# A change to a kernel

A Trainium2 kernel in raw Bass. Each change is traced through the code before it is run; then its result is given, and at the end why.

## The inputs

From the reference program:

~~~python
kernel_name = 'mk_prb_d1_jaxref_r4_8826d1'
_drawn_inputs = setup_inputs
def setup_inputs(seed: int=0):
    np.random.seed(seed)
    _w = jnp.asarray
    def _L0_attn_setup():
        import jax, jax.numpy as jnp
        import numpy as np
        DT_RANK = 64
        D_STATE = 16
        DIM_INNER = 256
        IN_FEATURES = 256
        def _combine(c1, c2):
            a1, b1 = c1
            a2, b2 = c2
            return (a1 * a2, a2 * b1 + b2)
        key = jax.random.key(seed)
        ks = jax.random.split(key, 4)
        B, L = (4, 512)
        x = jax.random.normal(ks[0], (B, L, IN_FEATURES), dtype=jnp.float32)
        W_deltaBC = jax.random.normal(ks[1], (DT_RANK + 2 * D_STATE, IN_FEATURES), dtype=jnp.float32) / np.sqrt(IN_FEATURES)
        W_dt = jax.random.normal(ks[2], (DIM_INNER, DT_RANK), dtype=jnp.float32) / np.sqrt(DT_RANK)
        b_dt = jax.random.normal(ks[3], (DIM_INNER,), dtype=jnp.float32) * 0.01
        A_log = jnp.log(jnp.tile(jnp.arange(1, D_STATE + 1, dtype=jnp.float32), (DIM_INNER, 1)))
        D_param = jnp.ones((DIM_INNER,), dtype=jnp.float32)
        return {'x': x, 'W_deltaBC': W_deltaBC, 'W_dt': W_dt, 'b_dt': b_dt, 'A_log': A_log, 'D_param': D_param}
    _L0_attn_in = _L0_attn_setup()
    def _L0_ffn_setup():
        import jax, jax.numpy as jnp
        import numpy as np
        B, S, H, E, K, F = (4, 512, 256, 8, 128, 1024)
        key = jax.random.key(seed)
        k0, k1, k2, k3 = jax.random.split(key, 4)
        sc = lambda d: 1.0 / np.sqrt(d).astype(np.float32)
        return {'x': jax.random.normal(k0, (B, S, H), jnp.float32), 'Wg': jax.random.normal(k1, (E, H), jnp.float32) * sc(H), 'W1': jax.random.normal(k2, (E, H, F), jnp.float32) * sc(H), 'b1': jnp.zeros((E, F), jnp.float32), 'W2': jax.random.normal(k3, (E, F, H), jnp.float32) * sc(F), 'b2': jnp.zeros((E, H), jnp.float32)}
    _L0_ffn_in = _L0_ffn_setup()
    _d = {'L0_attn_x': _L0_attn_in['x'], 'L0_attn_W_deltaBC': _L0_attn_in['W_deltaBC'], 'L0_attn_W_dt': _L0_attn_in['W_dt'], 'L0_attn_b_dt': _L0_attn_in['b_dt'], 'L0_attn_A_log': _L0_attn_in['A_log'], 'L0_attn_D_param': _L0_attn_in['D_param'], 'L0_ffn_Wg': _L0_ffn_in['Wg'], 'L0_ffn_W1': _L0_ffn_in['W1'], 'L0_ffn_b1': _L0_ffn_in['b1'], 'L0_ffn_W2': _L0_ffn_in['W2'], 'L0_ffn_b2': _L0_ffn_in['b2']}
    _x0 = _d['L0_attn_x']
    _d['L0_attn_x'] = jax.random.normal(jax.random.fold_in(jax.random.key(seed), 1), (32, 512, 256), dtype=_x0.dtype)
    del _x0
    return _d
def setup_inputs(seed=0):
    import zlib
    import numpy as np
    out = dict(_drawn_inputs(seed))
    spreads = {'L0_attn_D_param': (1.0, 0.2), 'L0_ffn_b1': (0.0, 0.8), 'L0_ffn_b2': (0.0, 0.764)}
    factors = {'L0_attn_b_dt': 8.0}
    for name, (base, spread) in spreads.items():
        noise = np.random.default_rng([zlib.crc32(name.encode()), seed]).standard_normal(out[name].shape)
        drawn = base * np.exp(spread * noise) if base else spread * noise
        out[name] = jnp.asarray(drawn.astype(out[name].dtype))
    for name, factor in factors.items():
        out[name] = (out[name] * factor).astype(out[name].dtype)
    return out
~~~

## The kernel

This version passes the check below. Parts that the changes do not touch are left out, as marked.

~~~python
import numpy as np
import concourse.bass as bass
from concourse import mybir
from contextlib import ExitStack
F32 = mybir.dt.float32
BF16 = mybir.dt.bfloat16
F32R = mybir.dt.float32r
U32 = mybir.dt.uint32
I32 = mybir.dt.int32
ALU = mybir.AluOpType
ACT = mybir.ActivationFunctionType
AX = mybir.AxisListType
P = 128
NB, T, D = 32, 512, 256
R, N = 64, 16
# ... lines 16 to 21 stand in the diff
SLOTS = 4
STEPS = N // SLOTS
BODY = 4
BU = BODY * SLOTS
NJ = NB // BODY
NU = NB * SLOTS
LATE = 6
EPS = 1e-5
GATE = 4
ROWS = 2 * GATE
# ... lines 32 to 35 left out
def wait(eng, sem, value):
    if not (isinstance(value, int) and value <= 0):
        eng.wait_ge(sem, value)
def there(index, count):
    return not isinstance(index, int) or 0 <= index < count
def build(nc, x, wdbc, wdt, bdt, alog, dpar, wg, w1, b1, w2, b2, out):
    ctx = ExitStack()
    with ctx:
        def sb(name, shape, dt=F32):
            return ctx.enter_context(nc.sbuf_tensor(name, shape, dt))
        def bank(name):
            return ctx.enter_context(nc.psum_tensor(name, [P, 512], F32))
# ... lines 48 to 54 stand in the diff
        xn_tiles = xn_rows.rearrange("(b p c) d -> b p c d", p=P, c=TC)
        w1_tiles = w1.rearrange("e (c p) f -> e p c f", p=P)
        w2_tiles = w2.rearrange("e (c p) d -> e p c d", p=P)
        ident = sb("ident", [P, P])
        pick = sb("pick", [3 * 2 * N, 2 * N], BF16)
# ... lines 60 to 71 stand in the diff
        w2_sb = sb("w2_sb", [P, 2, FC, D])
        decay = sb("decay", [P, 2, STEPS, HC, T])
        xnt = sb("xnt", [P, 2, HC, T])
        xr = sb("xr", [P, TC, D])
        delta = sb("delta", [P, 2, HC, T])
        du = sb("du", [P, 2, HC, T])
        skip = sb("skip", [P, HC, T])
        c_all = sb("c_all", [P, 2, STEPS, T])
        prod = sb("prod", [P, 4, HC, T])
# ... lines 81 to 91 stand in the diff
        hid = sb("hid", [P, 2, FC, UT])
        og = sb("og", [P, 2, UB, D])
# ... lines 94 to 97 left out
        xno = c_all[:, :, :, :].rearrange("p a b t -> p (a b t)").rearrange("p (r c d) -> p r c d", r=4, c=TC)
        xtr = delta[:, :, :, :]
        hflat = hid[:, :, :, :].rearrange("p a f t -> p (a f t)")
        at = [0]
        def small(*shape):
            n = int(np.prod(shape))
            at[0] += n
            t = hflat[:, at[0] - n:at[0]]
            return t.rearrange("p (a b) -> p a b", a=shape[0]) if len(shape) == 2 else t.rearrange(
                "p (a b c) -> p a b c", a=shape[0], b=shape[1])
        probs = small(TC, NB, E)
        stats, mv = small(4, TC, 6), small(4, TC, 2)
# ... lines 110 to 118 stand in the diff
        row_f = sb("row_f", [P, 2])
        b2_f = prod[0:E, 1, 0, 0:D]
        b2_hi, b2_mid, b2_lo = (prod[0:E, 1, 1, i * D // 2:(i + 1) * D // 2].bitcast(BF16) for i in range(3))
        bank_b = bank("bank_b")
        bank_t = bank("bank_t")
        bank_x = ctx.enter_context(nc.psum_tensor("bank_x", [P, 2, HC * T], F32))
        bank_lw = ctx.enter_context(nc.psum_tensor("bank_l", [P, 2, T], F32))
        bank_l = [bank_lw[:, 0, :], bank_lw[:, 1, :]]
        tr_banks = [bank_lw[:, :, :], bank_x[:, 0].rearrange("p (c t) -> p c t", c=HC)]
        picks_bank = [bank_l[0], bank_x[:, 1, 0:T]]
        lg_banks = [bank_x[:, 1, 0:T], bank_x[:, 1, T:2 * T]]
        params_in = sem("params_in")
        b1_in = sem("b1_in")
        ident_made = sem("ident_made")
        pick_made = sem("pick_made")
# ... lines 134 to 140 stand in the diff
        b2_moved = sem("b2_moved")
        x_in = [sem(f"x_in{i}") for i in range(8)]
# ... lines 143 to 149 left out
        xn_done = sem("xn_done")
        last_chunk = sem("last_chunk")
# ... lines 152 to 158 stand in the diff
        lexp_done = sem("lexp_done")
        lnorm = sem("lnorm")
# ... lines 161 to 163 left out
        round_op = sem("round_op")
        picks = sem("picks")
        picks_tr = sem("picks_tr")
        picks_done = sem("picks_done")
# ... lines 168 to 182 stand in the diff
        delta_done = sem("delta_done")
        du_done = sem("du_done")
# ... lines 185 to 191 stand in the diff
        prod_done = sem("prod_done")
        sum_done = sem("sum_done")
# ... lines 194 to 202 left out
        gelu_done = sem("gelu_done")
# ... lines 204 to 208 left out
        def expert_of(u):
            return u // 8 % E
        def y_slot(b):
            return 1 if b == NB - 1 else 3
        def through(emit, count):
            for j in range(count + 1):
# ... lines 215 to 217 left out
        def _(sp):
            def held(sem, value):
                wait(sp, sem, value)
            def load_w1(e, par, free):
                held(up_done, free)
                sp.dma_start(w1_sb[:, par], w1_tiles[e]).then_inc(w1_in[par], 16)
# ... lines 224 to 229 stand in the diff
                    if b == NB:
                        load_w1(0, 0, 0)
                    if there(b, NB):
                        held(xn_done, b - 7)
                        held(last_chunk, b - 7)
                        sp.dma_start(xin[:, r], x_tiles[b]).then_inc(x_in[r], 16)
                    if there(b - 7, NB):
# ... lines 237 to 242 stand in the diff
            through(rows, NB // ROWS)
            held(b2_step, 5)
# ... lines 245 to 250 stand in the diff
                sp.dma_start(xr[:], xn_tiles[b]).then_inc(xr_in, 16)
            load_rows(2)
            def residual(part):
                rows = slice(part * UB, part * UB + UB)
# ... lines 255 to 285 stand in the diff
                for k in range(BU):
                    m, sl = k // SLOTS, k % SLOTS
                    u, b = j * BU + k, j * BODY + m
                    if not there(b, NB):
# ... lines 290 to 301 stand in the diff
                        continue
                    if j == 0:
                        for part in (0, 1):
                            residual(HALF // UB + 2 * m + part)
                    if m == 0:
                        load_w1((j * 2 + 1) % E, 1, j * BU * 4)
                        load_w2((j * 2 + 1) % E, 1, j * BU)
                    if m == 2 and there(j + 1, NJ):
                        load_w1((j * 2 + 2) % E, 0, (j * BU + BU // 2) * 4)
                        load_w2((j * 2 + 2) % E, 0, j * BU + BU // 2)
            through(main, NJ)
            held(y_added, 16 * NB)
            for par in range(2):
                for i in range(UB):
                    held(scattered[par][i], 16 * NU // 2)
        @block.gpsimd
        def _(pool):
            nc.gpsimd.memset(ident[:], 0.0).then_inc(ident_made, 1)
            nc.gpsimd.memset(neg_half[:], -0.5).then_inc(consts_set, 1)
            pool.wait_ge(ident_made, 1)
            nc.gpsimd.affine_select(out=ident[:], in_=ident[:], compare_op=ALU.not_equal, fill=1.0, base=0,
# ... lines 323 to 325 left out
            for part in range(3):
                pool.wait_ge(pick_made, part + 1)
# ... lines 328 to 336 stand in the diff
                        wait(pool, rows_out[i4], (b - 1) // 4 * 16)
                        wait(pool, xn_tr, b - 4)
# ... lines 339 to 343 left out
                        wait(pool, xn_done, b - 3)
                        nc.gpsimd.tensor_tensor(rstd[:, r % 4], vare[:, r % 4], neg_half[:], ALU.pow).then_inc(rstd_done, 1)
# ... lines 346 to 360 stand in the diff
                for i in range(UB):
                    pool.indirect_dma_start(
# ... lines 363 to 367 left out
                nc.gpsimd.tensor_tensor(delta[:, par], delta[:, par], zabs[:], ALU.add).then_inc(delta_done, 1)
            def take_du(nb, par, loaded):
# ... lines 370 to 382 stand in the diff
                wait(pool, scattered[w % 2][c], w // 2 * 16)
                if batch_of(w, c) in y_before:
# ... lines 385 to 398 left out
            def main(j):
                for k in range(BU):
                    m, sl = k // SLOTS, k % SLOTS
# ... lines 402 to 406 left out
                    for i in range(STEPS):
                        n = sl * STEPS + i
                        s = b * N + n
                        if there(b, NB):
                            pool.wait_ge(prod_done, s + 1)
                            if n == 0:
                                pool.wait_ge(skip_done, b + 1)
                                wait(pool, y_tr, b * 2 - 2)
                                first = skip[:]
                            else:
                                pool.wait_ge(sum_done, s)
                                first = ysum[:, m % 2]
                            nc.gpsimd.tensor_tensor(ysum[:, m % 2], first, prod[:, i], ALU.add).then_inc(sum_done, 1)
                        if sl == 3 and i == 0 and there(b, NB) and there(b + 1, NB):
# ... lines 421 to 430 stand in the diff
                        if i in (1, 2) and there(u - 1, NU) and u < NU:
                            scatter(u - 1, i - 1)
# ... lines 433 to 439 left out
                        if i == 0 and u == NU:
                            add_y(NB - 1, NU)
# ... lines 442 to 452 stand in the diff
                    g, gq = q * 2 + r // GATE, r // GATE % 2
# ... lines 454 to 459 stand in the diff
                    if there(b - 1, NB):
                        i4 = (r - 1) % 4
# ... lines 462 to 468 left out
                    if there(b - 2, NB):
                        par = r % 2
                        act.wait_ge(xn_tr, b - 1)
                        if b in (4, 5):
# ... lines 473 to 499 stand in the diff
                wait(act, du_done, nb - 2)
                wait(act, decay_done, (nb - 2) * 2 * N)
                nc.scalar.activation(zabs[:, dt], bank_t[:], ACT.Abs, bias=bdt_sb[:, dt:dt + 1]).then_inc(z_taken, 1)
                nc.scalar.activation(delta[:, par, dt], bank_t[:], ACT.Relu, bias=bdt_sb[:, dt:dt + 1]).then_inc(z_taken, 1)
# ... lines 504 to 509 left out
            def skip_term(par, loaded, used):
                act.wait_ge(xnt_in[par], loaded)
                wait(act, sum_done, used)
                for dt in range(HC):
                    i = nc.scalar.activation(skip[:, dt], xnt[:, par, dt], ACT.Copy, scale=dpar_sb[:, dt:dt + 1])
                i.then_inc(skip_done, 1)
            def decays(par, dpar_, sl, free, nb, steps):
                act.wait_ge(delta_done, nb)
                wait(act, scan_done, free)
                for i in steps:
                    n = sl * STEPS + i
                    for dt in range(HC):
                        nc.scalar.activation(decay[:, par, i, dt, 1:T], delta[:, dpar_, dt, 1:T], ACT.Exp,
                                             scale=a_sb[:, dt, n:n + 1]).then_inc(decay_done, 1)
            def gelus(u, k, pair):
# ... lines 525 to 527 left out
                for f in (2 * pair, 2 * pair + 1):
                    nc.scalar.activation(hid[:, k % 2, f], bank_l[(pair + k) % 2][:, (f % 2) * UT:(f % 2 + 1) * UT],
                                         ACT.Gelu_apprx_tanh, bias=b1_all[:, expert_of(u) * FC + f:expert_of(u) * FC + f + 1]).then_inc(gelu_done, 1)
            def take_xr(b, par, dt):
                act.wait_ge(xr_tr, (b - 2) * HC + dt + 1)
# ... lines 533 to 539 stand in the diff
                wait(act, up_done, used)
                nc.scalar.copy(ext[:, k % 2], bank_t[:].rearrange("p (c t) -> p c t", c=HC)).then_inc(ext_done, 1)
# ... lines 542 to 549 left out
            act.wait_ge(probs_tr, 2)
            nc.scalar.copy(work[:, 1], bank_l[1][:]).then_inc(work_in, 1)
# ... lines 552 to 559 stand in the diff
            softplus_ln(1)
            take_ext(0, 1, 0)
            act.wait_ge(zero_set, 1)
            decays(0, 0, 0, 0, 1, range(STEPS))
            act.wait_ge(b1_in, 16)
# ... lines 565 to 570 stand in the diff
                    u, b = j * BU + k, j * BODY + m
                    v = u + 1
                    if there(v - 2, NU) and v - 2 < NU - 1:
                        scale_og(v - 2)
                    for pair in range(FC // 2):
# ... lines 576 to 581 left out
                        if pair == 1 and sl == 3 and there(b, NB) and there(b + 1, NB):
                            skip_term((m + 1) % 2, (j * 2 + (m + 1) // 2 + 1) * 16, b * N + 1)
# ... lines 584 to 589 left out
                    if sl == 3 and there(u, NU):
                        decays(k % 2, m % 2, sl, u * 4 - 4, b + 1, range(STEPS - 1, STEPS))
                    if there(u + 1, NU):
                        nd = ((k + 1) // SLOTS) % 2
                        decays((k + 1) % 2, nd, (sl + 1) % SLOTS, u * 4, b + (2 if sl == 3 else 1),
                               range(STEPS - 1 if sl == 2 else STEPS))
# ... lines 596 to 605 stand in the diff
                    if v == NU:
                        scale_og(NU - 1)
# ... lines 608 to 611 left out
                        nc.scalar.activation(warm[:], bdt_sb[:, 0:1], ACT.Gelu_apprx_tanh)
            through(main, NJ)
# ... lines 614 to 620 stand in the diff
            dve.wait_ge(row_made, 2)
            nc.vector.tensor_copy(row_f[:, 0:1], row_i[:, 1:2]).then_inc(row_made, 1)
            dve.wait_ge(row_made, 3)
            nc.vector.tensor_scalar(row_f[:, 1:2], row_f[:, 0:1], float(HALF * T), None, ALU.add).then_inc(row_made, 1)
# ... lines 625 to 636 left out
            def parameters():
                dve.wait_ge(params_in, 16 * 7)
                nc.vector.tensor_copy(b2_hi, b2_f).then_inc(b2_step, 1)
                dve.wait_ge(b2_step, 1)
                nc.vector.tensor_tensor(b2_f, b2_f, b2_hi, ALU.subtract).then_inc(b2_step, 1)
                dve.wait_ge(b2_step, 2)
                nc.vector.tensor_copy(b2_mid, b2_f).then_inc(b2_step, 1)
                dve.wait_ge(b2_step, 3)
# ... lines 645 to 654 stand in the diff
                    i4 = r % 4
                    g, gp = q * 2 + r // GATE, (r // GATE + 1) % 2
                    gq = 1 - gp
# ... lines 658 to 667 stand in the diff
                    if second:
                        dve.wait_ge(lexp_done, g - 1)
# ... lines 670 to 674 left out
                    if first:
                        dve.wait_ge(lmax_done, g - 1)
                        nc.vector.tensor_tensor(lsh[:, gq], lg, lmax[:, gq].unsqueeze(2).broadcast_to([P, TC * GATE, E]),
                                                ALU.subtract).then_inc(lsh_done, 1)
# ... lines 679 to 691 left out
                    if second:
                        dve.wait_ge(lnorm, g * 2 - 2)
                        nc.vector.tensor_tensor(probs[:, :, bass.ds(g * GATE - 2 * GATE, GATE), :],
                                                lexp[:, gq].rearrange("p (c b) e -> p c b e", c=TC),
                                                lrec[:, gq].rearrange("p (c b) -> p c b", c=TC).unsqueeze(3).broadcast_to([P, TC, GATE, E]),
# ... lines 697 to 706 left out
            def multiply_b(s, par, b):
                dve.wait_ge(b_ready, s + 1)
                dve.wait_ge(du_done, b + 1)
                wait(dve, prod_done, s - 1)
                nc.vector.tensor_tensor(bank_x[:, s % 2].rearrange("p (c t) -> p c t", c=HC), du[:, par],
                                        bank_b[:][:, None, :].broadcast_to([P, HC, T]), ALU.mult).then_inc(bx_done, 1)
# ... lines 713 to 716 left out
            def picks_out(half):
                dve.wait_ge(picks_tr, half + 1)
                for dst, part in ((idx_all, 0), (gate_all, 1)):
                    nc.vector.tensor_copy(dst[:, half * P:(half + 1) * P].rearrange("p (e b) -> p b e", e=E),
                                          picks_bank[half][:, part * P:(part + 1) * P].rearrange("p (b e) -> p b e", e=E)
                                          ).then_inc(picks_done, 1)
            dve.wait_ge(a_exp, 1)
            nc.vector.tensor_scalar(a_sb[:], a_sb[:], -1.0, None, ALU.mult).then_inc(a_made, 1)
# ... lines 725 to 741 left out
            def main(j):
                for k in range(BU):
                    m, sl = k // SLOTS, k % SLOTS
# ... lines 745 to 748 left out
                    for i in range(STEPS):
                        n = sl * STEPS + i
                        s = b * N + n
# ... lines 752 to 755 left out
                        if there(s + 1, NB * N):
                            multiply_b(s + 1, par if n < N - 1 else 1 - par, b if n < N - 1 else b + 1)
# ... lines 758 to 761 left out
                        nc.vector.tensor_tensor(prod[:, i], bank_x[:, s % 2].rearrange("p (c t) -> p c t", c=HC),
                                                c_all[:, u % 2, i][:, None, :].broadcast_to([P, HC, T]),
# ... lines 764 to 766 left out
        def _(pe):
            pe.wait_ge(ident_made, 2)
            def probs_lines(half, bank_, groups):
                pe.wait_ge(probs_done, groups)
                for c in range(TC):
                    i = nc.tensor.transpose(bank_[:, c * P:(c + 1) * P],
                                            probs[:, c, half * HALF:(half + 1) * HALF, :].rearrange("p b e -> p (b e)"), ident[:])
                i.then_inc(probs_tr, 1)
            def rows(q):
                for r in range(ROWS):
                    b = q * ROWS + r
                    par = r % 2
                    if b == TURN0:
                        probs_lines(0, bank_b, HALF // GATE)
                    if there(b, NB):
# ... lines 782 to 784 left out
                        for hc in range(HC):
                            for c in range(TC):
                                i = nc.tensor.transpose(tr_banks[par][:, hc, :].rearrange("p (r c) -> p c r", c=TC)[:, c],
# ... lines 788 to 822 stand in the diff
                wait(pe, ext_done, taken)
                for i in range(UB):
                    for hc in range(HC):
                        o = nc.tensor.transpose(bank_t[:, hc * UT + i * K:hc * UT + (i + 1) * K],
                                                ex[:, k % 2, i, hc * P:(hc + 1) * P], ident[:])
                o.then_inc(ex_tr, 1)
            def turn_rows(b, dt):
                pe.wait_ge(xr_in, (b - 1) * 16)
                for c in range(TC):
                    o = nc.tensor.transpose(bank_t[:].rearrange("p (r c) -> p c r", c=TC)[:, c], xr[:, c, dt * P:(dt + 1) * P], ident[:])
                o.then_inc(xr_tr, 1)
            def y_rows(par, half):
                for c in (2 * half, 2 * half + 1):
                    for dt in range(HC):
                        o = nc.tensor.transpose(bank_t[:, (c % 2) * D + dt * P:(c % 2) * D + (dt + 1) * P],
                                                ysum[:, par, dt, :].rearrange("p (r c) -> p c r", c=TC)[:, c], ident[:])
                o.then_inc(y_tr, 1)
            def spread_b(s, n, par):
# ... lines 841 to 850 stand in the diff
            def picks_lines(half):
                pe.wait_ge(picks, half + 1)
                nc.tensor.transpose(picks_bank[half][:, 0:P], idx_f[:, half], ident[:])
# ... lines 854 to 866 stand in the diff
            def up(v, q):
                e2 = v // 8 % 2
# ... lines 869 to 880 left out
                for f in (2 * q, 2 * q + 1):
                    for hc in range(HC):
                        i = nc.tensor.matmul(bank_l[(q + v) % 2][:, (f % 2) * UT:(f % 2 + 1) * UT],
                                             w1_sb[:, e2, hc, f * P:(f + 1) * P], ext[:, v % 2, hc],
                                             start=(hc == 0), stop=(hc == HC - 1))
                i.then_inc(up_done, 1)
            for q in range(FC // 2):
# ... lines 888 to 890 left out
            def main(j):
                for k in range(BU):
                    m, sl = k // SLOTS, k % SLOTS
                    u, b = j * BU + k, j * BODY + m
                    v = u + 1
                    for q in range(2 * STEPS):
                        s = u * STEPS + q // 2
                        n = sl * STEPS + q // 2
# ... lines 899 to 905 stand in the diff
                            expand(b + 2, 1)
                        if q == 0 and 0 < b < NB and sl == y_slot(b):
                            pe.wait_ge(sum_done, b * N)
                            y_rows((m - 1) % 2, 0)
# ... lines 910 to 925 stand in the diff
                                pe.wait_ge(yrow_done, b * 2 - 1)
                            if sl == 0 and there(b - 2, NB):
# ... lines 928 to 932 left out
                        if 0 <= dq < 4 and there(v - 1, NU):
# ... lines 934 to 946 left out
                            for f in range(4 * (dq % 2), 4 * (dq % 2) + 4):
                                i = nc.tensor.matmul(o, hid[:, w % 2, f, c * K:(c + 1) * K], w2_sb[:, w_par, f],
                                                     start=False, stop=(f == FC - 1 and c == UB - 1))
                            if dq == 3:
                                i.then_inc(down_done, 1)
                        if q == LATE:
# ... lines 953 to 960 stand in the diff
                                if not there(v + 1, NU):
                                    pe.wait_ge(yrow_done, b * 2 - 1)
                                y_rows((m - 1) % 2, 1)
                        if q in (5, 6) and u == NU:
                            pe.wait_ge(yrow_done, NB * 2 - 7 + q)
                            pe.wait_ge(sum_done, NB * N)
                            y_rows((NB - 1) % 2, q - 5)
            through(main, NJ)
_NAMES = ["x", "wdbc", "wdt", "bdt", "alog", "dpar", "wg", "w1", "b1", "w2", "b2"]
def kernel(**inputs):
# ... lines 971 to 973 left out
    laid = {
        "x": g["L0_attn_x"],
        "wdbc": g["L0_attn_W_deltaBC"].T,
        "wdt": g["L0_attn_W_dt"].T,
        "bdt": g["L0_attn_b_dt"].reshape(HC, P).T,
        "alog": g["L0_attn_A_log"].reshape(HC, P, N).transpose(1, 0, 2),
        "dpar": g["L0_attn_D_param"].reshape(HC, P).T,
        "wg": g["L0_ffn_Wg"].T,
        "w1": g["L0_ffn_W1"],
        "b1": g["L0_ffn_b1"].reshape(E, FC, P).transpose(2, 0, 1).reshape(P, E * FC),
        "w2": g["L0_ffn_W2"],
        "b2": g["L0_ffn_b2"],
# ... lines 986 to 988 left out
    for name in _NAMES:
        a = np.ascontiguousarray(laid[name])
        arrays[f"in_{name}"] = a
        args.append(nc.dram_tensor(f"in_{name}", a.shape, mybir.dt.from_np(a.dtype), kind="ExternalInput").ap())
    out = nc.dram_tensor("out_0", (NB, T, D), F32, kind="ExternalOutput").ap()
# ... lines 994 to 996 left out
~~~

## The check

Each version is built for the chip and then run in the instruction-level simulator with its race detector on. The run must end, and the outputs must be finite and agree with the reference within bounds. A version can fail by a data race, a semaphore race, a deadlock, NaN or inf, wrong values, a read of memory that it has not written, or a refusal by the build. The simulator fills memory that was never written with NaN and refuses most reads of bytes that still belong to an earlier tile.

## Change 1, to the kernel above

~~~diff
--- before.py
+++ after.py
@@ -16,6 +16,9 @@
 E, K, F = 8, 128, 1024
 TC, HC, FC = T // P, D // P, F // P
 BC = R + 2 * N
+PJ = E + BC
+SPLIT = P // N
+NG = NB // SPLIT
 HALF = NB // 2
 UB = 2
 UT = UB * K
@@ -48,7 +51,8 @@
         def sem(name):
             return ctx.enter_context(nc.semaphore(name))
         xn_rows = nc.dram_tensor("xn_rows", [NB * T, D], F32, kind="Internal").ap()
-        c_rows = nc.dram_tensor("c_rows", [NB, N, T], F32, kind="Internal").ap()
+        bc_rows = nc.dram_tensor("bc_rows", [NB, BC, T], F32, kind="Internal").ap()
+        b_rows = nc.dram_tensor("b_rows", [3, NB * N, T], BF16, kind="Internal").ap()
         x_tiles = x.rearrange("b (p c) d -> b p c d", p=P)
         out_rows = out.rearrange("b t d -> (b t) d")
         out_tiles = out.rearrange("b (p c) d -> b p c d", p=P)
@@ -60,12 +64,11 @@
         ones3 = sb("ones3", [3, P], BF16)
         neg_half = sb("neg_half", [P, TC])
         warm = sb("warm", [P, 1])
-        wdbc_sb = sb("wdbc_sb", [P, HC, BC])
+        wpj_sb = sb("wpj_sb", [P, HC, PJ])
         wdt_sb = sb("wdt_sb", [R, D])
         bdt_sb = sb("bdt_sb", [P, HC])
         a_sb = sb("a_sb", [P, HC, N])
         dpar_sb = sb("dpar_sb", [P, HC])
-        wg_sb = sb("wg_sb", [P, HC, E])
         b1_all = sb("b1_all", [P, E * FC])
         b2_all = sb("b2_all", [3, E * D], BF16)
         w1_sb = sb("w1_sb", [P, 2, HC, F])
@@ -81,11 +84,8 @@
         ysum = sb("ysum", [P, 2, HC, T])
         zabs = sb("zabs", [P, HC, T])
         yrow = sb("yrow", [P, 2, TC, D])
-        bc_all = sb("bc_all", [BC, T])
-        bc_hi = sb("bc_hi", [P, T], BF16)
-        bc_mid = sb("bc_mid", [P, T], BF16)
-        bc_lo = sb("bc_lo", [P, T], BF16)
-        bc_rest = sb("bc_rest", [P, T])
+        rank = sb("rank", [R, T])
+        b_parts = sb("b_parts", [P, 3, 2, T], BF16)
         bcs = sb("bcs", [3 * 2 * N, 2, T], BF16)
         ex = sb("ex", [P, 2, UB, D])
         ext = sb("ext", [P, 2, HC, UT])
@@ -110,9 +110,9 @@
         lsh, lexp = small(2, TC * GATE, E), small(2, TC * GATE, E)
         vare, rstd, shift = (small(4, TC) for _ in range(3))
         lmax, lsum, lrec = (small(2, TC * GATE) for _ in range(3))
-        wg_wide = small(HC * GATE, GATE * E)
-        lgt = small(1, T)[0:GATE * E, 0]
         work = prod[:, 0, :, :]
+        proj = prod[0:PJ, 2:4, :, :].rearrange("p a b t -> p (a b) t")
+        b_whole = ysum[:, :, :, :].rearrange("p a b t -> p (a b) t")
         vals, idx_f = small(2, K), small(2, K)
         idx_u = small(2, K).bitcast(U32)
         row_i = sb("row_i", [P, 2], I32)
@@ -134,7 +134,7 @@
         row_made = sem("row_made")
         consts_set = sem("consts_set")
         zero_set = sem("zero_set")
-        wide_set = sem("wide_set")
+        stack_set = sem("stack_set")
         a_exp = sem("a_exp")
         a_made = sem("a_made")
         b2_step = sem("b2_step")
@@ -152,7 +152,8 @@
         xn_tr = sem("xn_tr")
         xnt_done = sem("xnt_done")
         logits_done = sem("logits_done")
-        lgt_done = sem("lgt_done")
+        proj_done = sem("proj_done")
+        proj_out = [sem(f"proj_out{i}") for i in range(4)]
         lg_tr = sem("lg_tr")
         lmax_done = sem("lmax_done")
         lsh_done = sem("lsh_done")
@@ -168,15 +169,13 @@
         xnt_in = [sem(f"xnt_in{i}") for i in range(2)]
         xr_in = sem("xr_in")
         xr_tr = sem("xr_tr")
-        bc_proj = sem("bc_proj")
         hi_done = sem("hi_done")
-        all_done = sem("all_done")
         rest_done = sem("rest_done")
         mid_done = sem("mid_done")
         lo_done = sem("lo_done")
-        hi_moved = sem("hi_moved")
-        lo_moved = sem("lo_moved")
-        mid_moved = sem("mid_moved")
+        parts_out = [sem(f"parts_out{i}") for i in range(2)]
+        rank_in = sem("rank_in")
+        b_in = [sem(f"b_in{i}") for i in range(2)]
         z_done = sem("z_done")
         z_taken = sem("z_taken")
         sp_step = sem("sp_step")
@@ -185,7 +184,6 @@
         skip_done = sem("skip_done")
         decay_done = sem("decay_done")
         b_ready = sem("b_ready")
-        c_out = sem("c_out")
         c_in = [sem(f"c_in{i}") for i in range(2)]
         bx_done = sem("bx_done")
         scan_done = sem("scan_done")
@@ -224,6 +222,26 @@
             def load_w2(e, par, free):
                 held(down_done, free)
                 sp.dma_start(w2_sb[:, par], w2_tiles[e]).then_inc(w2_in[par], 16)
+            def store_proj(b):
+                held(proj_done, b + 1)
+                sp.dma_start(bc_rows[b], proj[E:PJ, b % 4]).then_inc(proj_out[b % 4], 16)
+                sp.dma_start(b_whole[b % SPLIT * N:b % SPLIT * N + N, b // SPLIT],
+                             proj[E + R:E + R + N, b % 4]).then_inc(proj_out[b % 4], 16)
+            def store_parts(g):
+                for part, done in enumerate((hi_done, mid_done, lo_done)):
+                    held(done, g + 1)
+                    sp.dma_start(b_rows[part, g * P:(g + 1) * P, :], b_parts[:, part, g % 2]).then_inc(parts_out[g % 2], 16)
+            def load_b(nb, par, used):
+                g = (nb - 1) // SPLIT
+                held(parts_out[g % 2], (g // 2 + 1) * 48)
+                held(b_ready, used)
+                held(stack_set, 1)
+                for part in range(3):
+                    sp.dma_start(bcs[2 * N * part:2 * N * part + N, par],
+                                 b_rows[part, nb * N - N:nb * N, :]).then_inc(b_in[par], 16)
+            def load_rank(nb):
+                held(z_done, nb * 2 - 2)
+                sp.dma_start(rank[:], bc_rows[nb - 1, 0:R, :]).then_inc(rank_in, 16)
             def rows(q):
                 for r in range(ROWS):
                     b = q * ROWS + r
@@ -237,6 +255,10 @@
                         held(xn_done, b - 6)
                         held(last_chunk, b - 6)
                         sp.dma_start(xn_tiles[b - 7], xno[:, (b - 7) % 4]).then_inc(rows_out[(b - 7) % 4], 16)
+                    if there(b - 9, NB):
+                        store_proj(b - 9)
+                    if b in (3 * SPLIT + 3, 4 * SPLIT + 3):
+                        store_parts(b // SPLIT - 3)
                     if b in (8, 9):
                         held(xnt_done, b * 2 - 14)
                         sp.dma_start(xnt[:, b - 8], xtr[:, b - 8]).then_inc(xnt_in[b - 8], 16)
@@ -245,6 +267,11 @@
             for row, part in enumerate((b2_hi, b2_mid, b2_lo)):
                 sp.dma_start(b2_all[row:row + 1, :].rearrange("p (e d) -> p e d", e=E), part).then_inc(b2_moved, 16)
             load_w2(0, 0, 0)
+            store_proj(NB - 1)
+            for r in range(4):
+                held(proj_out[r], 32 * NB // 4)
+            load_rank(1)
+            load_b(1, 0, 0)
             def load_rows(b):
                 held(rows_out[b % 4], (b // 4 + 1) * 16)
                 held(xr_tr, (b - 2) * HC)
@@ -255,31 +282,17 @@
                 sp.dma_start(out[rows], x[rows]).then_inc(resid_out[part * UB // HALF], 16)
             for part in range(4):
                 residual(part)
-            def move_high(nb, par, used):
-                held(all_done, nb)
-                sp.dma_start(c_rows[nb - 1], bc_all[BC - N:BC, :]).then_inc(c_out, 16)
-                held(hi_done, nb)
-                held(b_ready, used)
-                sp.dma_start(bcs[0:32, par], bc_hi[64:96, :]).then_inc(hi_moved, 16)
-            def move_mid(nb, par):
-                held(mid_done, nb)
-                sp.dma_start(bcs[32:64, par], bc_mid[64:96, :]).then_inc(mid_moved, 16)
-            def move_low(nb, par):
-                held(lo_done, nb)
-                sp.dma_start(bcs[64:96, par], bc_lo[64:96, :]).then_inc(lo_moved, 16)
             def load_c(u):
-                held(c_out, (u // SLOTS + 1) * 16)
                 held(prod_done, (u - 1) * STEPS)
                 first = u % SLOTS * STEPS
-                sp.dma_start(c_all[:, u % 2], c_rows[u // SLOTS:u // SLOTS + 1, first:first + STEPS, :]
+                sp.dma_start(c_all[:, u % 2], bc_rows[u // SLOTS:u // SLOTS + 1, R + N + first:R + N + first + STEPS, :]
                              .broadcast_to([P, STEPS, T])).then_inc(c_in[u % 2], 16)
-            move_high(1, 0, 0)
-            move_mid(1, 0)
-            move_low(1, 0)
             for r in range(4):
                 held(rows_out[r], 16 * NB // 4)
             held(xn_tr, NB)
             load_c(0)
+            for g in range(2, NG):
+                store_parts(g)
             for part in range(4, HALF // UB):
                 residual(part)
             def main(j):
@@ -290,12 +303,10 @@
                         continue
                     if there(u + 1, NU):
                         load_c(u + 1)
+                    if sl == 0 and there(b + 1, NB):
+                        load_rank(b + 2)
                     if sl == 1 and there(b + 1, NB):
-                        move_high(b + 2, (m + 1) % 2, b * N)
-                    if sl == 2 and there(b + 1, NB):
-                        move_mid(b + 2, (m + 1) % 2)
-                    if sl == 3 and there(b + 1, NB):
-                        move_low(b + 2, (m + 1) % 2)
+                        load_b(b + 2, (m + 1) % 2, b * N)
                     if sl == 2 and there(b + 3, NB):
                         load_rows(b + 3)
                     if sl != 0:
@@ -328,9 +339,20 @@
                 nc.gpsimd.affine_select(out=pick[:], in_=pick[:], compare_op=ALU.not_equal, fill=1.0,
                                         base=-32 * part, pattern=[[-1, 2 * N]],
                                         channel_multiplier=1).then_inc(pick_made, 1)
+            def split_rest(g):
+                pool.wait_ge(hi_done, g + 1)
+                nc.gpsimd.tensor_tensor(b_whole[:, g], b_whole[:, g], b_parts[:, 0, g % 2], ALU.subtract).then_inc(rest_done, 1)
+            def split_lo(g):
+                pool.wait_ge(mid_done, g + 1)
+                wait(pool, parts_out[g % 2], g // 2 * 48)
+                nc.gpsimd.tensor_tensor(b_parts[:, 2, g % 2], b_whole[:, g], b_parts[:, 1, g % 2], ALU.subtract).then_inc(lo_done, 1)
             def rows(q):
                 for r in range(ROWS):
                     b = q * ROWS + r
+                    if b in (2 * SPLIT + 1, 3 * SPLIT + 1, 4 * SPLIT + 1):
+                        split_rest(b // SPLIT - 2)
+                    if b in (2 * SPLIT + 3, 3 * SPLIT + 3, 4 * SPLIT + 3):
+                        split_lo(b // SPLIT - 2)
                     if there(b - 1, NB):
                         i4, c = (r - 1) % 4, TC - 1
                         pool.wait_ge(shift_done, b)
@@ -346,15 +368,6 @@
             through(rows, NB // ROWS)
             for r in range(4):
                 pool.wait_ge(rows_out[r], 16 * NB // 4)
-            def take_rest(nb):
-                pool.wait_ge(all_done, nb)
-                pool.wait_ge(hi_done, nb)
-                wait(pool, lo_done, nb - 1)
-                nc.gpsimd.tensor_tensor(bc_rest[0:BC, :], bc_all[:], bc_hi[0:BC, :], ALU.subtract).then_inc(rest_done, 1)
-            def take_lo(nb):
-                pool.wait_ge(mid_done, nb)
-                wait(pool, lo_moved, nb * 16 - 16)
-                nc.gpsimd.tensor_tensor(bc_lo[0:BC, :], bc_rest[0:BC, :], bc_mid[0:BC, :], ALU.subtract).then_inc(lo_done, 1)
             def gather(u):
                 wait(pool, ex_tr, u - 1)
                 pool.wait_ge(picks_done, 2 + u // 64 * 2)
@@ -370,13 +383,13 @@
                 pool.wait_ge(delta_done, nb)
                 pool.wait_ge(xnt_in[par], loaded)
                 nc.gpsimd.tensor_tensor(du[:, par], delta[:, par], xnt[:, par], ALU.mult).then_inc(du_done, 1)
-            take_rest(1)
-            take_lo(1)
             for v in range(2):
                 gather(v)
             take_delta(1, 0)
             take_du(1, 0, 16)
             gather(2)
+            split_rest(NG - 1)
+            split_lo(NG - 1)
             y_before = {}
             def scatter(w, c):
                 pool.wait_ge(og_done, w * UB + UB)
@@ -421,10 +434,6 @@
                             take_delta(b + 2, (m + 1) % 2)
                             wait(pool, bx_done, b * N)
                             take_du(b + 2, (m + 1) % 2, (j * 2 + (m + 1) // 2 + 1) * 16)
-                        if sl == 1 and i == 0 and there(b, NB) and there(b + 1, NB):
-                            take_rest(b + 2)
-                        if sl == 2 and i == 1 and there(b, NB) and there(b + 1, NB):
-                            take_lo(b + 2)
                         if i == 0:
                             if there(u + 3, NU):
                                 gather(u + 3)
@@ -442,11 +451,20 @@
             through(main, NJ)
         @block.scalar
         def _(act):
-            for dst, src in ((wg_sb[:], wg.rearrange("(c p) e -> p c e", p=P)), (a_sb[:], alog), (b2_f, b2),
-                             (wdbc_sb[:], wdbc.rearrange("(c p) m -> p c m", p=P)), (wdt_sb[:], wdt),
+            for dst, src in ((wpj_sb[:, :, 0:E], wg.rearrange("(c p) e -> p c e", p=P)), (a_sb[:], alog), (b2_f, b2),
+                             (wpj_sb[:, :, E:PJ], wdbc.rearrange("(c p) m -> p c m", p=P)), (wdt_sb[:], wdt),
                              (bdt_sb[:], bdt), (dpar_sb[:], dpar)):
                 act.dma_start(dst, src).then_inc(params_in, 16)
             act.dma_start(b1_all[:], b1).then_inc(b1_in, 16)
+            def split_hi(g):
+                for r in range(4):
+                    act.wait_ge(proj_out[r], (g + 1) * SPLIT // 4 * 32)
+                wait(act, parts_out[g % 2], g // 2 * 48)
+                nc.scalar.copy(b_parts[:, 0, g % 2], b_whole[:, g]).then_inc(hi_done, 1)
+            def split_mid(g):
+                act.wait_ge(rest_done, g + 1)
+                wait(act, parts_out[g % 2], g // 2 * 48)
+                nc.scalar.copy(b_parts[:, 1, g % 2], b_whole[:, g]).then_inc(mid_done, 1)
             def rows(q):
                 for r in range(ROWS):
                     b = q * ROWS + r
@@ -454,6 +472,10 @@
                     if b == 5:
                         act.wait_ge(params_in, 16 * 7)
                         nc.scalar.activation(a_sb[:], a_sb[:], ACT.Exp).then_inc(a_exp, 1)
+                    if b in (2 * SPLIT, 3 * SPLIT, 4 * SPLIT):
+                        split_hi(b // SPLIT - 2)
+                    if b in (2 * SPLIT + 2, 3 * SPLIT + 2, 4 * SPLIT + 2):
+                        split_mid(b // SPLIT - 2)
                     if b == TURN0 + 2:
                         act.wait_ge(probs_tr, 1)
                         nc.scalar.copy(work[:, 0], bank_b[:]).then_inc(work_in, 1)
@@ -473,27 +495,19 @@
                             act.wait_ge(xnt_in[par], 16)
                         wait(act, logits_done, b - 3)
                         nc.scalar.copy(xtr[:, par], tr_banks[par]).then_inc(xnt_done, 2)
+                    if there(b - 3, NB):
+                        act.wait_ge(logits_done, b - 2)
+                        wait(act, proj_out[(r - 3) % 4], (b - 3) // 4 * 32)
+                        wait(act, lg_tr, (b - 3) // GATE)
+                        nc.scalar.copy(proj[:, (r - 3) % 4], lg_banks[(r - 3) % 2][0:PJ, :]).then_inc(proj_done, 1)
                     if r % GATE == 1 and there(g - 2, NB // GATE):
                         act.wait_ge(lsh_done, g - 1)
                         nc.scalar.activation(lexp[:, gq], lsh[:, gq], ACT.Exp).then_inc(lexp_done, 1)
             through(rows, NB // ROWS)
-            def take_bc(nb):
-                act.wait_ge(bc_proj, nb)
-                wait(act, rest_done, nb - 1)
-                wait(act, z_done, nb * 2 - 2)
-                wait(act, c_out, nb * 16 - 16)
-                nc.scalar.copy(bc_all[:], bank_t[0:BC, :]).then_inc(all_done, 1)
-                wait(act, hi_moved, nb * 16 - 16)
-                nc.scalar.copy(bc_hi[0:BC, :], bank_t[0:BC, :]).then_inc(hi_done, 1)
             def take_yrow(half, y):
                 act.wait_ge(y_tr, y * 2 + half + 1)
                 wait(act, y_added, (y - 1) * 16)
                 nc.scalar.copy(yrow[:, y % 2, 2 * half:2 * half + 2], bank_t[:].rearrange("p (c d) -> p c d", c=2)).then_inc(yrow_done, 1)
-            def take_mid(nb):
-                act.wait_ge(rest_done, nb)
-                wait(act, mid_moved, nb * 16 - 16)
-                wait(act, lo_done, nb - 1)
-                nc.scalar.copy(bc_mid[0:BC, :], bc_rest[0:BC, :]).then_inc(mid_done, 1)
             def take_z(nb, par, dt):
                 act.wait_ge(z_done, nb * 2 - 1 + dt)
                 wait(act, delta_done, nb - 1)
@@ -533,7 +547,6 @@
                 if dt == 0:
                     act.wait_ge(du_done, b - 1)
                     act.wait_ge(skip_done, b - 1)
-                    act.wait_ge(bc_proj, b - 1)
                 nc.scalar.copy(xnt[:, par, dt], bank_t[:]).then_inc(xnt_in[par], 16 // HC)
             def take_ext(k, nu, used):
                 act.wait_ge(ex_tr, nu)
@@ -552,8 +565,6 @@
             act.wait_ge(a_made, 1)
             act.wait_ge(logits_done, NB)
             skip_term(0, 16, 0)
-            take_bc(1)
-            take_mid(1)
             for dt in range(HC):
                 take_z(1, 0, dt)
             softplus_exp(1)
@@ -565,6 +576,8 @@
             for pair in range(FC // 2):
                 gelus(0, 0, pair)
             take_ext(1, 2, 0)
+            split_hi(NG - 1)
+            split_mid(NG - 1)
             def main(j):
                 for k in range(BU):
                     m, sl = k // SLOTS, k % SLOTS
@@ -596,10 +609,7 @@
                     if there(b, NB) and there(b + 1, NB):
                         if sl == 2:
                             softplus_ln(b + 2)
-                        if sl == 0:
-                            take_bc(b + 2)
                         if sl == 1:
-                            take_mid(b + 2)
                             take_z(b + 2, (m + 1) % 2, 0)
                     if 0 < b < NB and sl == y_slot(b):
                         take_yrow(1, b - 1)
@@ -614,7 +624,7 @@
         @block.vector
         def _(dve):
             nc.vector.memset(ones3[:], 1.0).then_inc(consts_set, 1)
-            nc.vector.memset(wg_wide, 0.0).then_inc(wide_set, 1)
+            nc.vector.memset(bcs[:], 0.0).then_inc(stack_set, 1)
             dve.wait_ge(row_made, 1)
             nc.vector.tensor_scalar(row_i[:, 1:2], row_i[:, 0:1], P - E, (T // E).bit_length() - 1, ALU.bitwise_and,
                                     ALU.logical_shift_left).then_inc(row_made, 1)
@@ -645,10 +655,6 @@
                 nc.vector.tensor_tensor(b2_f, b2_f, b2_mid, ALU.subtract).then_inc(b2_step, 1)
                 dve.wait_ge(b2_step, 4)
                 nc.vector.tensor_copy(b2_lo, b2_f).then_inc(b2_step, 1)
-                for hc in range(HC):
-                    for place in range(GATE):
-                        dve.wait_ge(wide_set, 1)
-                        nc.vector.tensor_copy(wg_wide[:, hc * GATE + place, place * E:(place + 1) * E], wg_sb[:, hc]).then_inc(wide_set, 1)
             def rows(q):
                 for r in range(ROWS):
                     b = q * ROWS + r
@@ -658,10 +664,6 @@
                     first = r % GATE == 1 and there(g - 2, NB // GATE)
                     second = r % GATE == 3 and there(g - 2, NB // GATE)
                     lg = bank_t[:, 0:TC * GATE * E].rearrange("p (a e) -> p a e", e=E)
-                    if r % GATE == 3 and there(g - 1, NB // GATE):
-                        dve.wait_ge(logits_done, g * GATE)
-                        wait(dve, lg_tr, g - 1)
-                        nc.vector.tensor_copy(lgt, lg_banks[gp][0:GATE * E, :]).then_inc(lgt_done, 1)
                     if first:
                         dve.wait_ge(lg_tr, g - 1)
                         nc.vector.reduce_max(lmax[:, gq], lg, axis=AX.X).then_inc(lmax_done, 1)
@@ -788,35 +790,28 @@
                                                         xno[:, r % 4, c, hc * P:(hc + 1) * P], ident[:])
                         i.then_inc(xn_tr, 1)
                     if there(b - 1, NB):
-                        pp, place = (r - 1) % 2, (r - 1) % GATE
-                        lg = lg_banks[(r - 1) // GATE % 2]
+                        pp = (r - 1) % 2
                         pe.wait_ge(xnt_done, b * 2)
-                        if place == 0:
-                            wait(pe, lgt_done, q * 2 + (r - 1) // GATE - 1)
+                        wait(pe, proj_done, b - 2)
                         if b == 1:
-                            pe.wait_ge(wide_set, 1 + HC * GATE)
+                            pe.wait_ge(params_in, 16 * 7)
                         for hc in range(HC):
-                            i = nc.tensor.matmul(lg[0:GATE * E, :], wg_wide[:, hc * GATE + place], xtr[:, pp, hc],
-                                                 start=(place == 0 and hc == 0), stop=(place == GATE - 1 and hc == HC - 1))
+                            i = nc.tensor.matmul(lg_banks[pp][0:PJ, :], wpj_sb[:, hc], xtr[:, pp, hc],
+                                                 start=(hc == 0), stop=(hc == HC - 1))
                         i.then_inc(logits_done, 1)
                     g = q * 2 + r // GATE
                     if r % GATE == 1 and there(g - 1, NB // GATE):
-                        pe.wait_ge(lgt_done, g)
+                        pe.wait_ge(proj_done, g * GATE)
                         wait(pe, lsh_done, g - 1)
                         for c in range(TC):
-                            i = nc.tensor.transpose(bank_t[:, c * GATE * E:(c + 1) * GATE * E], lgt[:, c * P:(c + 1) * P],
-                                                    ident[0:GATE * E, 0:GATE * E])
+                            for place in range(GATE):
+                                i = nc.tensor.transpose(bank_t[:, (c * GATE + place) * E:(c * GATE + place + 1) * E],
+                                                        proj[0:E, place, c * P:(c + 1) * P], ident[0:E, 0:E])
                         i.then_inc(lg_tr, 1)
             through(rows, NB // ROWS)
-            def project(nb, par, loaded):
-                pe.wait_ge(xnt_in[par], loaded)
-                for hc in range(HC):
-                    i = nc.tensor.matmul(bank_t[0:BC, :], wdbc_sb[:, hc], xnt[:, par, hc],
-                                         start=(hc == 0), stop=(hc == HC - 1))
-                i.then_inc(bc_proj, 1)
             def expand(nb, dt):
-                pe.wait_ge(all_done, nb)
-                nc.tensor.matmul(bank_t[:], wdt_sb[:, dt * P:(dt + 1) * P], bc_all[0:R, :],
+                pe.wait_ge(rank_in, nb * 16)
+                nc.tensor.matmul(bank_t[:], wdt_sb[:, dt * P:(dt + 1) * P], rank[:],
                                  start=True, stop=True).then_inc(z_done, 1)
             def chosen_columns(k, count, taken):
                 pe.wait_ge(gathered[k % 2], count)
@@ -841,10 +836,8 @@
                 wait(pe, bx_done, s)
                 nc.tensor.matmul(bank_b[:], pick[:, n:n + 1].broadcast_to([3 * 2 * N, P]), bcs[:, par],
                                  start=True, stop=True).then_inc(b_ready, 1)
-            def stack_whole(b):
-                pe.wait_ge(hi_moved, b * 16 + 16)
-                pe.wait_ge(mid_moved, b * 16 + 16)
-                pe.wait_ge(lo_moved, b * 16 + 16)
+            def stack_whole(par, count):
+                pe.wait_ge(b_in[par], count)
             pe.wait_ge(pick_made, 4)
             pe.wait_ge(consts_set, 2)
             pe.wait_ge(b2_moved, 16 * 3)
@@ -854,13 +847,11 @@
                 nc.tensor.transpose(picks_bank[half][:, P:2 * P], vals[:, half], ident[:]).then_inc(picks_tr, 1)
             probs_lines(1, bank_l[1], NB // GATE)
             picks_lines(0)
-            project(1, 0, 16)
-            pe.wait_ge(hi_done, 1)
             expand(1, 0)
             pe.wait_ge(z_taken, 2)
             expand(1, 1)
             pe.wait_ge(work_in, 2)
-            stack_whole(0)
+            stack_whole(0, 48)
             spread_b(0, 0, 0)
             pe.wait_ge(z_taken, 4)
             chosen_columns(0, 32, 0)
@@ -899,7 +890,7 @@
                         if there(b, NB):
                             if q % 2 == 0 and there(s + 1, NB * N):
                                 if n == N - 1:
-                                    stack_whole(b + 1)
+                                    stack_whole((m + 1) % 2, (j * 2 + (m + 1) // 2 + 1) * 48)
                                 spread_b(s + 1, (n + 1) % N, m % 2 if n < N - 1 else (m + 1) % 2)
                         if q == 0 and sl == 2 and there(b, NB) and there(b + 1, NB):
                             pe.wait_ge(z_taken, b * 4 + 6)
@@ -910,16 +901,10 @@
                         if q == 1 and sl < HC and there(b, NB) and there(b + 2, NB):
                             if sl == 0:
                                 wait(pe, yrow_done, b * 2 - 2)
-                            if sl == 1:
-                                pe.wait_ge(all_done, b + 2)
-                                pe.wait_ge(hi_done, b + 2)
                             turn_rows(b + 2, sl)
                         if q == 3 and there(v + 1, NU):
                             if sl < HC and there(b, NB) and there(b + 2, NB):
                                 pe.wait_ge(xnt_in[m % 2], (b // 2 + 1) * 16 + (sl + 1) * 16 // HC)
-                            if sl == 1 and there(b + 1, NB):
-                                pe.wait_ge(all_done, b + 2)
-                                pe.wait_ge(hi_done, b + 2)
                             if sl == 2 and there(b + 1, NB):
                                 pe.wait_ge(z_taken, b * 4 + 8)
                             if sl == y_slot(b) and there(b - 1, NB):
@@ -953,8 +938,6 @@
                             if there(v + 1, NU):
                                 pe.wait_ge(ext_done, v + 2)
                             if there(u, NU) and there(b + 1, NB):
-                                if sl == 0:
-                                    project(b + 2, (m + 1) % 2, (j * 2 + (m + 1) // 2 + 1) * 16)
                                 if sl == 1:
                                     expand(b + 2, 0)
                             if 0 < b < NB and sl == y_slot(b):
~~~

### Trace

1. The hunks in order, facts only.
- Constants: PJ = 8+96 = 104, SPLIT = 8, NG = 4.
- DRAM: `c_rows` becomes `bc_rows` [32,96,512] and `b_rows` [3,512,512] bf16.
- SBUF: `wpj_sb` replaces `wdbc_sb` and `wg_sb`; `rank` and `b_parts` replace `bc_all`, the three split buffers and `bc_rest`. `proj` aliases `prod[0:104, 2:4]`; `b_whole` aliases `ysum`.
- Semaphores: `stack_set`, `proj_done`, `proj_out[4]`, `parts_out[2]`, `rank_in`, `b_in[2]` come in; seven go.
- SP: `store_proj`, `store_parts`, `load_b`, `load_rank`; the three moves go.
- Pool: `split_rest`, `split_lo`, four per kernel. ACT: `split_hi`, `split_mid`, a copy into `proj`; `take_bc`, `take_mid` and a `bc_proj` wait go.
- DVE: memset of `bcs`; the `lgt` copy and wide-weight copies go.
- PE: one 104-row projection per batch, 16 small transposes per group, `expand` from `rank`; `project` and its bank_t waits go.

2. Shapes and space. The matmul is stationary [128,104], moving [128,512], output [104,512] in one bank (`bank_x[:,1,0:T]` or `[:,1,T:2T]`). The Trainium skill's PSUM page limits a matmul output to one 2 KiB bank, which 512 fp32 fill exactly. Transposes take [8,128] with `ident[0:E, 0:E]` and give [128,8]. ACT's copy starts at partition 0. Slices at partitions 8 and 72 are only DMA operands. SBUF: out go 768+64+2048+3072+2048 = 8000 bytes, in come 832+2048+6144 = 9024, so growth is 1 KiB. The visible large buffers come to about 180 KiB, so there is room.

3. Row order of the weights. Columns 0:8 are the gate, 8:104 are rank, B, C. `bc_rows` holds rank at 0:64, B at 64:80, C at 80:96; `load_c` starts at R+N = 80, `load_rank` at 0. B goes from `proj[72:88]` to partition b%8*16, column b//8; `b_rows` row g*128+p is b*16+n, and `load_b` reads nb*16-16 to nb*16. These agree. The `wpj_sb` DMAs remain among the seven `params_in`; PE waits for 112 at b = 1, before the first read.

4. Are the slots of `proj` safe? ACT at row b copies batch b-3 after `logits_done` b-2, `proj_out` (b-3)//4*32 and `lg_tr` (b-3)//4. Batch 4 into slot 0 waits for 32 (both DMAs of batch 0) and for one group transposed. PE's group g-1 at row 4g+1 waits `proj_done` 4g, so batches 4g-4..4g-1 sit in slots 0..3. Batch 31: ACT row 34 waits `lg_tr` 7 and `proj_out[3]` 224. PE's reuse of `lg_banks[pp]` waits `proj_done` b-2, meaning batch b-3 has been taken. Closed.

5. Do the rows deadlock? ACT row 4g+3 needs PE row 4g+1, which needs ACT rows up to 4g+2 and DVE's row 4g+1. ACT row b needs SP row b+2 (batch b-7 stored); SP row b+2 holds `xn_done` b-4, produced several rows earlier. The early pinch: ACT row 5 waits on `xnt_in[1]` from SP row 9, and SP row 9 now first does `store_proj(0)`, which holds `proj_done` 1. That comes from ACT row 3, before row 5. No cycle.

6. The split chain. `split_hi(0)` at ACT row 16 waits 64 on each `proj_out`, reached by SP row 16 (`store_proj(7)`). Then Pool row 17, ACT row 18, Pool row 19; SP row 27 stores the parts. Each stage waits on the one before: `hi_done`, `rest_done`, `mid_done`, `lo_done`. Slot reuse: `split_hi(2)` at row 32 waits `parts_out[0]` 48, reached by SP row 27. Group 3 waits `parts_out[1]` 48 from row 35 and `proj_out` 256. ACT reaches it after `take_ext(1, 2, 0)`, Pool after `gather(2)`; neither needs an SP command behind `store_parts(3)`, since rank, weights and first B rows were issued earlier. Closed.

7. Could shared semaphores be met by partial increments? Per `parts_out`, group 2's DMAs issue only after 48 was observed by ACT. Per `proj_out`, the next pair of DMAs follows a copy that waited for the preceding full count. `b_in[par]`: batch b+1 waits ((b+1)//2+1)*48; its loads hold `b_ready` b*N, which follows PE's wait for the preceding 48. Waits are at full counts, as the Trainium skill's DMA page requires.

8. Aliases at the turn to main. DVE writes `prod[:, 2]` while a store could still read `proj`? SP holds `proj_out` 256 on all four before `load_c(0)`; DVE's product reads `c_all`. Its `c_in` wait is in left-out lines, but the consumption of `c_all` is unchanged, and DVE has seen the last `lg_tr` through its reduce. Pool writes `ysum[:, 0]` at batch 0: it holds groups 0 and 1, whose `lo_done` 2 SP held at row 35, before `load_c(0)`. Groups 2 and 3 are in `ysum[:, 1]`, first written at batch 1; Pool itself waited `mid_done` 4, and its own `split_lo(3)` is reached through `store_parts(3)`, later `load_c`, then `prod_done`. Left-out lines 94-97 might name a further alias; nothing printed does.

9. `bcs`. Only 16 of each 32 rows are loaded; does PE read NaN in the others? DVE's memset covers all of it, SP holds `stack_set` 1 before loading, PE waits `b_in`. Zero rows add nothing. The `pick` rows 32*part+n still select n < 16.

10. bank_t after the removed waits. sl 0: `turn_rows` dt 0, taken (`xnt_in`), chosen columns, `ext_done` waited at LATE; nothing follows now. sl 1 q 1: `turn_rows` dt 1 therefore meets a free bank. sl 1 q 3: `xnt_in` covers it; for b = 30 with no turn, the bank has been free since the previous `ext_done`. sl 1 LATE: `expand(b+2, 0)` after `ext_done`; sl 2 q 0 waits `z_taken` b*4+6, q 3 waits b*4+8. In the prologue `expand(1, 0)` follows `probs_lines(1, ..., 8)`, whose `probs_done` comes after DVE's last read of the bank. Clear.

11. `rank` and `xnt`. `load_rank(b+2)` holds `z_done` 2b+2: both expands of nb = b+1 are done. PE waits `rank_in` nb*16. The dropped `bc_proj` wait in `take_xr` protected only `project`'s read of `xnt`; the readers left are `du` and `skip`, both still awaited.

12. picks_bank[1] is `lg_banks[0]`: PE waited `proj_done` 32 at row 33, so ACT's reads are over. DVE's first products in `bank_x` follow its wait for `lg_tr` 8, which follows the same count.

13. Weighing. No certain fault was met. The riskiest new access is Pool's write of `ysum` over `b_whole`, closed by `held(done, g + 1)` in `store_parts` ahead of the `load_c` that releases the products. What remains is the unseen alias lines. The forecast is a pass.

Verdict before the run: it passes the check (chance of passing: 82 in 100).

### Result

The version failed with a data race.

~~~text
RaceCondition: Single-core race (core 0)
WRITE(hid) without proper synchronization with prior op READ(hid) which is DVE instruction #432, but this WRITE is only synchronized with DVE instructions through #429.
Prior Instruction I-11988 : DVE MatchReplace out=[dt.float32@prod_set+512:[[4096, 128], [1, 512]]] in=[dt.float32@hid_set+1952:[[4096, 128], [1, 8]], dt.float32@prod_set+512:[[4096, 128], [1, 512]]] imm_value=-1.0  update:S[round_op]++1
Current Instruction I-6112 : ACT Activation out=[dt.float32@hid_set+1792:[[4096, 128], [1, 256]]] in=[dt.float32@bank_l_set+768:[[1024, 128], [1, 256]], dt.float32@b1_all_set+7:[[64, 128], [1, 1]], 1, 0] func=ActivationFunctionType.Gelu_apprx_tanh  update:S[gelu_done]++1
~~~

## Trying a fix

Unit 0's GELU writes `hid` elements 1792 to 2047, while DVE MatchReplace reads eight values at 1952 in half 1 of `vals`. `small()` packs its tiles from 0: `probs`, `stats`, `mv`, `lsh`, `lexp`, the three `small(4, TC)` tiles and the three `lmax` tiles end at 1808. Before the change, `wg_wide` (256) and `lgt` (512) followed, so `vals` began at 2576, in `hid[:, 1]`. Deleting both puts `vals` at 1808 to 2063, across `hid[:, 0]`. ACT's `gelus(0, 0, pair)` is not ordered after half 1's rounds: unit 0 needs only the first two `picks_done`, and the message shows ACT synchronized only through DVE #429. The repair can keep the pick tiles outside `hid[:, 0]`. Reserving the 768 deleted elements restores their original offsets without delaying ACT; a new wait would.

~~~diff
--- before.py
+++ after.py
@@ -114,4 +114,5 @@
         proj = prod[0:PJ, 2:4, :, :].rearrange("p a b t -> p (a b) t")
         b_whole = ysum[:, :, :, :].rearrange("p a b t -> p (a b) t")
+        at[0] += HC * GATE * GATE * E + T
         vals, idx_f = small(2, K), small(2, K)
         idx_u = small(2, K).bitcast(U32)
~~~

`vals` returns to 2576 to 2831, `idx_f` to 2832 to 3087 and `idx_u` to 3088 to 3343, all inside the existing 4096 elements and outside unit 0's 0 to 2047. Their later reuse by unit 1 keeps the order it had before the change, and SBUF does not grow. A hidden fault in the reordered main loop, in `bank_t` or in the new B and rank loads remains possible, but their counts close on recounting. Chance of passing: 85 in 100.

The patched version passed the check.

The run confirms that the 768-element gap removes the race and that the check found no second fault; the patched version was not run on a chip. It cures the fault and adds no wait. It gives up only the closer packing of the `small` tiles in `hid`, and the printed lines show no other place to mend. The forecast's unchanged order for unit 1 rests partly on left-out lines.

## Why change 1 failed

Where two views of one tensor cover the same bytes and different engines use them, a read through one and a write through the other need an order. That comes from the message and from the Trainium skill's architecture page, which calls unsynced concurrent access to the same memory a real hazard, so a chip is exposed too. Overwritten gates or hidden values are the likely damage (not run). Before the change no wait kept this pair apart: the place of `vals` did.

The trace in hindsight. No step visited the `small` chain. Step 1 listed the vanished copies ("the `lgt` copy and wide-weight copies go") but not that the deleted `wg_wide` and `lgt` allocations move every later view. Step 2 summed only `sb` buffers. Step 8, "Aliases at the turn to main", covered `prod` and `ysum`, then said of further aliases "nothing printed does"; that was false. `hflat`, the body of `small` with `at[0] += n`, all sizes and `hid = sb("hid", [P, 2, FC, UT])` are printed, so 1808 against the 2048 boundary could have been added up.

The prologue's `gelus(0, 0, pair)` and the `gather` wait `2 + u // 64 * 2` would then have shown unit 0 running without half 1 of the picks. Step 13's "No certain fault was met" rests on that gap, and its "What remains is the unseen alias lines" was false: the alias that failed is printed. The 8000 and 9024 bytes of step 2 are right. Step 1's "seven go" is a miscount without bearing on the fault: the diff removes eight semaphores, `wide_set`, `lgt_done`, `bc_proj`, `all_done`, `hi_moved`, `lo_moved`, `mid_moved` and `c_out`.

To carry over. When a change deletes, adds or resizes a buffer in a bump-allocated scratch region laid over another tensor, recompute the offsets of every view allocated after it, and check which accesses of the underlying tensor now overlap views still in use without an order between them.
